# A change to a kernel

A Trainium2 kernel in Tile for eight cores. Each change is traced through the code before it is run; then its result is given, and at the end why.

## The inputs

From the reference program:

~~~python
kernel_name = 'mk_decoder_postln_d1_seqx_r8_d5aff5'
~~~

The reference program's inputs, by name, type and shape, before any split over the cores:

~~~text
x: bfloat16 [64, 64, 256]
ctx_2048: bfloat16 [64, 64, 256]
mask_1xSxS2_ff0: bfloat16 [1, 64, 64]
L0_attn_qkv: bfloat16 [256, 768]
L0_attn_o_proj: bfloat16 [256, 256]
L0_attn_gamma: bfloat16 [256]
L0_attn_beta: bfloat16 [256]
L0_xattn_Wq: bfloat16 [256, 2048]
L0_xattn_bq: bfloat16 [2048]
L0_xattn_Wk: bfloat16 [256, 512]
L0_xattn_bk: bfloat16 [512]
L0_xattn_Wv: bfloat16 [256, 512]
L0_xattn_bv: bfloat16 [512]
L0_xattn_Wo: bfloat16 [2048, 256]
L0_xattn_qn_w: bfloat16 [128]
L0_xattn_kn_w: bfloat16 [128]
L0_ffn_gate_w: bfloat16 [64, 256]
L0_ffn_gu_w: bfloat16 [64, 128, 256]
L0_ffn_dp_w: bfloat16 [64, 256, 64]
L0_ffn_sh_gate_w: bfloat16 [64, 256]
L0_ffn_sh_up_w: bfloat16 [64, 256]
L0_ffn_sh_down_w: bfloat16 [256, 64]
L0_ffn_sh_gate1_w: bfloat16 [1, 256]
~~~

## The kernel

This version passes the check below.

~~~python
import math
from contextlib import ExitStack
import concourse.bass as bass
from concourse import mybir
from concourse.kernels.custom_comms.mesh import tile_mesh_allgather_device
F32 = mybir.dt.float32
BF = mybir.dt.bfloat16
I32 = mybir.dt.int32
ALU = mybir.AluOpType
AF = mybir.ActivationFunctionType
AX = mybir.AxisListType
GROUPS = [list(range(8))]
SH = ("core_a", "core_b", "hbm")
NT = 4
def input_shard_spec():
    return {
        "x": (SH, None, None),
        "ctx_2048": (SH, None, None),
        "L0_ffn_gu_w": (None, SH, None),
        "L0_ffn_dp_w": (None, SH, None),
    }
def interleave(*gens):
    gens = list(gens)
    while gens:
        for g in list(gens):
            if next(g, "end") == "end":
                gens.remove(g)
def lock(*gens, skew=0):
    live = dict(enumerate(gens))
    step = 0
    while live:
        w = 0
        for t in list(live):
            if step >= t * skew:
                r = next(live[t], "end")
                if r == "end":
                    del live[t]
                else:
                    w += r or 0
        step += 1
        yield w
def chain(*gens):
    for g in gens:
        yield from g
def run(main, *fillers):
    for _ in main:
        for g, n in fillers:
            for _ in range(n):
                next(g, None)
def kernel(tc, ins, outs):
    nc = tc.nc
    out = outs[0]
    V, S, G, T = nc.vector, nc.scalar, nc.gpsimd, nc.tensor
    with ExitStack() as st:
        sb = st.enter_context(tc.sbuf_pool(name="const", bufs=1))
        wk = st.enter_context(tc.sbuf_pool(name="work", bufs=2))
        w4 = st.enter_context(tc.sbuf_pool(name="work4", bufs=4))
        w1 = st.enter_context(tc.sbuf_pool(name="work1", bufs=1))
        wb = st.enter_context(tc.sbuf_pool(name="big", bufs=6))
        wa = st.enter_context(tc.sbuf_pool(name="big2", bufs=2))
        wm = st.enter_context(tc.sbuf_pool(name="mid", bufs=5))
        psT = st.enter_context(tc.psum_pool(name="psT", bufs=1))
        psA = st.enter_context(tc.psum_pool(name="psA", bufs=3))
        psG = st.enter_context(tc.psum_pool(name="psG", bufs=3))
        psO = st.enter_context(tc.psum_pool(name="psO", bufs=1))
        S.preload_act_table_set("natural_log_exp_and_others")
        tpb = psT.tile([128, 2, 512], BF, name="tpb")
        tpn = [0]
        def tp_tile(shape):
            tpn[0] += 1
            n = math.prod(shape[1:])
            ap = tpb[0:shape[0], tpn[0] % 2, 0:n]
            return ap.rearrange("p (a b) -> p a b", a=shape[1]) if len(shape) == 3 else ap
        def load(name, shape, src, eng=None, dt=BF):
            t = sb.tile(shape, dt, name=name)
            (eng or nc.sync).dma_start(out=t[:], in_=src)
            return t
        xf = ins["x"].rearrange("b s h -> (b s) h")
        x_sb = load("x_sb", [128, NT, 256], xf.rearrange("(t p) h -> p t h", p=128))
        rows = sb.tile([6, 128], BF, name="rows")
        S.dma_start(out=rows[0:2, :], in_=ins["L0_attn_gamma"].rearrange("(k p) -> k p", p=128))
        S.dma_start(out=rows[2:4, :], in_=ins["L0_attn_beta"].rearrange("(k p) -> k p", p=128))
        qkv = load("qkv", [128, 2, 768], ins["L0_attn_qkv"].rearrange("(k p) n -> p k n", p=128))
        ctx = load("ctx", [128, NT, 256], ins["ctx_2048"].rearrange("b s h -> (b s) h").rearrange("(t p) h -> p t h", p=128))
        rows2 = sb.tile([4, 128], BF, name="rows2")
        S.dma_start(out=rows2[0:1, :], in_=ins["L0_xattn_qn_w"][:].unsqueeze(0))
        S.dma_start(out=rows2[1:2, :], in_=ins["L0_xattn_kn_w"][:].unsqueeze(0))
        S.dma_start(out=rows2[2:4, :], in_=ins["L0_ffn_sh_gate1_w"].rearrange("o (k p) -> (o k) p", p=128))
        Wk = load("Wk", [128, 2, 512], ins["L0_xattn_Wk"].rearrange("(k p) n -> p k n", p=128))
        brow = sb.tile([128, 3072], BF, name="brow")
        V.memset(brow[:], 0.0)
        G.dma_start(out=brow[0:1, 2048:2560], in_=ins["L0_xattn_bk"][:].unsqueeze(0))
        G.dma_start(out=brow[0:1, 2560:3072], in_=ins["L0_xattn_bv"][:].unsqueeze(0))
        G.dma_start(out=brow[0:1, 0:2048], in_=ins["L0_xattn_bq"][:].unsqueeze(0))
        msk = sb.tile([128, 64], BF, name="msk")
        for i in range(2):
            G.dma_start(out=msk[i * 64:(i + 1) * 64, :], in_=ins["mask_1xSxS2_ff0"][0])
        Wv = load("Wv", [128, 2, 512], ins["L0_xattn_Wv"].rearrange("(k p) n -> p k n", p=128))
        wo1 = load("wo1", [128, 2, 256], ins["L0_attn_o_proj"].rearrange("(k p) n -> p k n", p=128))
        gun = w1.tile([128, 8, 256], BF, name="gun")
        dpn = w1.tile([128, 32, 64], BF, name="dpn")
        gv = ins["L0_ffn_gu_w"].rearrange("e (q j) h -> j e q h", j=2)
        for j in range(2):
            nc.sync.dma_start(out=gun[j * 64:(j + 1) * 64, :, :], in_=gv[j])
        Wq = w1.tile([128, 2, 2048], BF, name="Wq", tag="wqe")
        nc.sync.dma_start(out=Wq[:], in_=ins["L0_xattn_Wq"].rearrange("(k p) n -> p k n", p=128))
        for j in range(2):
            nc.sync.dma_start(out=dpn[j * 64:(j + 1) * 64, :, :], in_=ins["L0_ffn_dp_w"][:, :, :])
        Wo = load("Wo", [128, 16, 256], ins["L0_xattn_Wo"].rearrange("(k p) n -> p k n", p=128))
        gwn = load("gwn", [64, 256], ins["L0_ffn_gate_w"][:, :])
        shn = sb.tile([128, 256], BF, name="shn")
        nc.sync.dma_start(out=shn[0:64, :], in_=ins["L0_ffn_sh_gate_w"][:, :])
        nc.sync.dma_start(out=shn[64:128, :], in_=ins["L0_ffn_sh_up_w"][:, :])
        shd = load("shd", [128, 2, 64], ins["L0_ffn_sh_down_w"].rearrange("(k p) i -> p k i", k=2))
        ident = sb.tile([128, 128], BF, name="ident")
        G.memset(ident[:], 0.0)
        G.affine_select(out=ident[:], in_=ident[:], compare_op=ALU.not_equal, fill=1.0, base=0,
                        pattern=[[-1, 128]], channel_multiplier=1)
        cm = sb.tile([128, 128], F32, name="cm")
        G.memset(cm[:], 0.0)
        G.affine_select(out=cm[:], in_=cm[:], compare_op=ALU.is_ge, fill=-1e30, base=0,
                        pattern=[[-1, 128]], channel_multiplier=1)
        G.affine_select(out=cm[:, 0:64], in_=cm[:, 0:64], compare_op=ALU.is_ge, fill=-1e30, base=63,
                        pattern=[[0, 64]], channel_multiplier=-1)
        ones = sb.tile([128, 1], BF, name="ones")
        V.memset(ones[:], 1.0)
        orow = sb.tile([128, 128], BF, name="orow")
        V.memset(orow[:], 1.0)
        e5 = sb.tile([128, 1], F32, name="e5")
        V.memset(e5[:], 1e-5)
        e6 = sb.tile([128, 1], F32, name="e6")
        V.memset(e6[:], 1e-6)
        mhalf = sb.tile([128, 4], F32, name="mhalf")
        V.memset(mhalf[:], -0.5)
        grp = {"kind": None, "prev": [], "cur": []}
        def act(kind, *a, **kw):
            i = S.activation(*a, **kw).ins
            if kind != grp["kind"]:
                grp["kind"], grp["prev"], grp["cur"] = kind, grp["cur"], []
            grp["cur"].append(i)
            for p in grp["prev"]:
                tc.add_manual_dep(i, p.name, mybir.DependencyInfo(mybir.DependencyClass.NoSync,
                                                                  mybir.DependencyReason.DATA), reason="act table group")
        def rstd_of(dst, var, eps, scale=1.0):
            act("E", dst, var, AF.Ln, bias=eps[:], scale=scale)
            act("E", dst, dst, AF.Exp, scale=-0.5)
        def pow_rstd(x, n, sfx=""):
            rs = w4.tile([128, n], F32, name=f"pw{n}{sfx}")
            G.tensor_tensor(out=rs[:], in0=x, in1=mhalf[:, 0:n], op=ALU.pow)
            return rs
        def ln_stats(y, table=False, sfx=""):
            stt = w4.tile([128, 6], F32, name="bnst" + sfx)
            V.bn_stats(out=stt[:], in_=y)
            mv = w4.tile([128, 2], F32, name="bnmv" + sfx)
            V.bn_aggr(out=mv[:], in_=stt[:])
            if not table:
                V.tensor_scalar(out=mv[:, 1:2], in0=mv[:, 1:2], scalar1=1e-5, scalar2=None, op0=ALU.add)
                return mv, pow_rstd(mv[:, 1:2], 1, sfx)
            rs = w4.tile([128, 1], F32, name="bnrs" + sfx)
            rstd_of(rs[:], mv[:, 1:2], e5)
            return mv, rs
        def ln_apply(eng, dst, y, mv, rs):
            eng.tensor_scalar(out=dst, in0=y, scalar1=mv[:, 0:1], scalar2=rs[:], op0=ALU.subtract, op1=ALU.mult)
        tpp = tp_tile([128, 6])
        T.transpose(tpp[:], rows[:], ident[0:6, 0:6])
        prA = sb.tile([128, 6], F32, name="prA")
        V.tensor_copy(out=prA[:, 0:4], in_=tpp[:, 0:4])
        gam = [prA[:, k:k + 1] for k in range(2)]
        bet = [prA[:, 2 + k:3 + k] for k in range(2)]
        xnT = sb.tile([128, 2, 512], BF, name="xnT")
        x2x = w1.tile([128, NT, 256], BF, name="x2x")
        qk1 = w1.tile([128, 4, 512], BF, name="qk1")
        v1 = sb.tile([128, NT, 256], BF, name="v1")
        def ring(t, kind, shape, dt):
            if t >= 2:
                return psG.tile(shape, dt, name="gu", tag="gu")
            return tp_tile(shape) if kind == "tp" else psA.tile(shape, dt, name=kind, tag=kind)
        def self_pre(t):
            xn = wk.tile([128, 256], BF, name="xn")
            mv, rs = ln_stats(x_sb[:, t, :], t < 2, "f" if t > 1 else "")
            ln_apply(V, xn[:], x_sb[:, t, :], mv, rs)
            G.tensor_tensor(out=x2x[:, t, :], in0=x_sb[:, t, :], in1=x_sb[:, t, :], op=ALU.add)
            yield
            tp = ring(t, "tp", [128, 2, 128], BF)
            for k in range(2):
                T.transpose(tp[:, k, :], xn[:, k * 128:(k + 1) * 128], ident[:])
            for k in range(2):
                V.tensor_scalar(out=xnT[:, k, t * 128:(t + 1) * 128], in0=tp[:, k, :], scalar1=gam[k],
                                scalar2=bet[k], op0=ALU.mult, op1=ALU.add)
            yield
        def self_proj(P):
            cs = slice(P * 256, P * 256 + 256)
            for m in range(2):
                ps = ring(2 * P, "mm", [128, 2, 256], F32)
                for n in range(2):
                    for k in range(2):
                        T.matmul(ps[:, n, :], lhsT=qkv[:, k, (m * 2 + n) * 128:(m * 2 + n + 1) * 128],
                                 rhs=xnT[:, k, cs], start=k == 0, stop=k == 1)
                S.copy(qk1[:, 2 * m:2 * m + 2, cs], ps[:])
            yield
            ps = ring(2 * P, "mm", [128, 2, 256], F32)
            for u in range(2):
                t = P * 2 + u
                for k in range(2):
                    T.matmul(ps[:, u, :], lhsT=xnT[:, k, t * 128:(t + 1) * 128],
                             rhs=qkv[:, k, 512:768], start=k == 0, stop=k == 1)
            S.copy(v1[:, P * 2:P * 2 + 2, :], ps[:])
            yield
        x1f = sb.tile([128, NT, 256], F32, name="x1f")
        x1 = sb.tile([128, NT, 256], BF, name="x1")
        x2 = x1f
        x2T = sb.tile([128, 2, 512], BF, name="x2T")
        WT = sb.tile([128, 512], BF, name="WT")
        sg = sb.tile([128, NT], F32, name="sg")
        def self_tile(t):
            ts = slice(t * 128, (t + 1) * 128)
            sps = ring(t, "mm", [128, 128], F32)
            for k in range(2):
                T.matmul(sps[:], lhsT=qk1[:, k, ts], rhs=qk1[:, 2 + k, ts], start=k == 0, stop=k == 1)
            ssb = wk.tile([128, 128], F32, name="ssb")
            V.scalar_tensor_tensor(out=ssb[:], in0=sps[:], scalar=1.0 / 16, in1=cm[:], op0=ALU.mult, op1=ALU.add)
            mx = w4.tile([128, 1], F32, name="mx1")
            V.tensor_reduce(out=mx[:], in_=ssb[:], axis=AX.X, op=ALU.max, negate=True)
            yield
            p1 = wk.tile([128, 128], BF, name="p1")
            sm = w4.tile([128, 1], F32, name="sm1")
            act("E", p1[:], ssb[:], AF.Exp, bias=mx[:], accum_out=sm[:])
            V.reciprocal(out=sm[:], in_=sm[:])
            tp = ring(t, "tp", [128, 128], BF)
            T.transpose(tp[:], p1[:], ident[:])
            pT = wk.tile([128, 128], BF, name="pT1")
            V.tensor_copy(out=pT[:], in_=tp[:])
            yield
            aps = ring(t, "mm", [128, 2, 128], F32)
            for k in range(2):
                T.matmul(aps[:, k, :], lhsT=v1[:, t, k * 128:(k + 1) * 128], rhs=pT[:], start=True, stop=True)
            aT = wk.tile([128, 2, 128], BF, name="aT1")
            S.copy(aT[:], aps[:])
            yield
            ops = ring(t, "mm", [128, 256], F32)
            for k in range(2):
                T.matmul(ops[:], lhsT=aT[:, k, :], rhs=wo1[:, k, :], start=k == 0, stop=k == 1)
            y = wk.tile([128, 256], F32, name="yf")
            V.scalar_tensor_tensor(out=y[:], in0=ops[:], scalar=sm[:], in1=x2x[:, t, :], op0=ALU.mult, op1=ALU.add)
            mv, rs = ln_stats(y[:], t < 2, "f" if t > 1 else "")
            ln_apply(V, x1[:, t, :], y[:], mv, rs)
            ln_apply(V, x1f[:, t, :], y[:], mv, rs)
            yield
        tpp = tp_tile([128, 4])
        T.transpose(tpp[:], rows2[:], ident[0:4, 0:4])
        prB = sb.tile([128, 4], F32, name="prB")
        V.tensor_copy(out=prB[:], in_=tpp[:])
        wqk = sb.tile([128, 1], F32, name="wqk")
        V.tensor_tensor(out=wqk[:], in0=prB[:, 0:1], in1=prB[:, 1:2], op=ALU.mult)
        guT = sb.tile([128, 8, 2048], BF, name="guT")
        dpT = sb.tile([128, 8, 1024], BF, name="dpT")
        def expert_weights():
            gul = w1.tile([128, 2, 8, 128], BF, name="gul")
            for k in range(2):
                for h in range(2):
                    tp = psO.tile([128, 4, 128], BF, name="mo", tag="mo")
                    for q in range(4):
                        T.transpose(tp[:, q, :], gun[:, h * 4 + q, k * 128:(k + 1) * 128], ident[:])
                    S.copy(gul[:, k, h * 4:h * 4 + 4], tp[:])
                    yield
            tile_mesh_allgather_device(tc, guT[:], gul[:].rearrange("p k q e -> p (k q e)"), "R p f -> S p R f",
                                       replica_groups=GROUPS)
            dpl = w1.tile([128, 32, 32], BF, name="dpl")
            for j in range(2):
                js = slice(j * 64, (j + 1) * 64)
                G.tensor_copy(out=dpl[js], in_=dpn[js].rearrange("p h (q j) -> p j q h", j=2)[:, j])
            tile_mesh_allgather_device(tc, dpT[:], dpl[:].rearrange("p q h -> p (q h)"), "R p f -> S p R f",
                                       replica_groups=GROUPS)
            yield
        guv = guT[:].rearrange("p r (k q e) -> p r k q e", k=2, q=8)
        dpv = dpT[:].rearrange("p r (q h) -> p q r h", q=32)
        ctxT = sb.tile([128, 2, 512], BF, name="ctxT")
        kT = sb.tile([128, 4, 512], BF, name="kT")
        v2 = sb.tile([128, NT, 512], BF, name="v2")
        def kv_tile(t):
            ts = slice(t * 128, (t + 1) * 128)
            tp = psG.tile([128, 2, 128], BF, name="gu", tag="gu")
            for k in range(2):
                T.transpose(tp[:, k, :], ctx[:, t, k * 128:(k + 1) * 128], ident[:])
            V.tensor_copy(out=ctxT[:, :, ts], in_=tp[:])
            yield
            ps = psG.tile([128, 4, 128], F32, name="gu", tag="gu")
            psf = ps[:].rearrange("p k d -> p (k d)")
            T.matmul(psf, lhsT=orow[:], rhs=brow[:, 2048:2560], start=True, stop=False)
            for k in range(2):
                T.matmul(psf, lhsT=ctxT[:, k, ts], rhs=Wk[:, k, :], start=False, stop=k == 1)
            ksq = wk.tile([128, 4, 128], BF, name="ksq")
            S.activation(ksq[:], ps[:], AF.Square)
            kss = w4.tile([128, 4], F32, name="kss")
            V.tensor_reduce(out=kss[:], in_=ksq[:], axis=AX.X, op=ALU.add)
            V.tensor_scalar(out=kss[:], in0=kss[:], scalar1=128e-6, scalar2=None, op0=ALU.add)
            kss = pow_rstd(kss[:], 4)
            kn = wk.tile([128, 4, 128], BF, name="kn")
            V.tensor_tensor(out=kn[:], in0=ps[:], in1=kss[:].unsqueeze(2).to_broadcast([128, 4, 128]), op=ALU.mult)
            yield
            tp = psG.tile([128, 4, 128], BF, name="gu", tag="gu")
            for k in range(4):
                T.transpose(tp[:, k, :], kn[:, k, :], ident[:])
            S.activation(kT[:, :, ts], tp[:], AF.Copy, scale=wqk[:])
            ps = psG.tile([128, 512], F32, name="gu", tag="gu")
            T.matmul(ps[:], lhsT=orow[:], rhs=brow[:, 2560:3072], start=True, stop=False)
            for k in range(2):
                T.matmul(ps[:], lhsT=ctxT[:, k, ts], rhs=Wv[:, k, :], start=False, stop=k == 1)
            S.copy(v2[:, t, :], ps[:])
            yield
        gwT = sb.tile([128, 2, 65], BF, name="gwT")
        shT = sb.tile([128, 2, 128], BF, name="shT")
        sdT = sb.tile([64, 2, 128], BF, name="sdT")
        def small_weights():
            tp = psO.tile([128, 2, 64], BF, name="mo", tag="mo")
            for k in range(2):
                T.transpose(tp[:, k, :], gwn[:, k * 128:(k + 1) * 128], ident[0:64, 0:64])
            V.tensor_copy(out=gwT[:, :, 0:64], in_=tp[:])
            V.tensor_copy(out=gwT[:, :, 64], in_=prB[:, 2:4])
            tp = psO.tile([128, 2, 128], BF, name="mo", tag="mo")
            for k in range(2):
                T.transpose(tp[:, k, :], shn[:, k * 128:(k + 1) * 128], ident[:])
            V.tensor_copy(out=shT[:], in_=tp[:])
            sps = psO.tile([64, 2, 128], BF, name="mo", tag="mo")
            for k in range(2):
                T.transpose(sps[:, k, :], shd[:, k, :], ident[:])
            V.tensor_copy(out=sdT[:], in_=sps[:])
            yield
        def cross_tile(t):
            def early(shape):
                return (psA if t < 2 else psG).tile(shape, F32, name="mm", tag="mm" if t < 2 else "gu")
            tp = tp_tile([128, 2, 128]) if t < 2 else psG.tile([128, 2, 128], BF, name="gu", tag="gu")
            for k in range(2):
                T.transpose(tp[:, k, :], x1[:, t, k * 128:(k + 1) * 128], ident[:])
            x1T = wk.tile([128, 2, 128], BF, name="x1T")
            V.tensor_copy(out=x1T[:], in_=tp[:])
            yield 0.5
            qT = wb.tile([128, 2, 16, 64], BF, name="qT", tag="b")
            sq = wb.tile([128, 2, 16, 64], BF, name="sq", tag="b")
            for g in range(4):
                ps = early([128, 4, 128])
                for h in range(4):
                    hh = slice((g * 4 + h) * 128, (g * 4 + h + 1) * 128)
                    T.matmul(ps[:, h, :], lhsT=brow[:, hh], rhs=orow[:], start=True, stop=False)
                    for k in range(2):
                        T.matmul(ps[:, h, :], lhsT=Wq[:, k, hh], rhs=x1T[:, k, :], start=False, stop=k == 1)
                qs = qT[:, :, g * 4:(g + 1) * 4, :]
                S.copy(qs.rearrange("p b h s -> p h b s"), ps[:].rearrange("p h (b s) -> p h b s", b=2))
                (V if g else G).tensor_tensor(out=sq[:, :, g * 4:(g + 1) * 4, :], in0=qs, in1=qs, op=ALU.mult)
                if g % 2:
                    yield 1.0
            ss = early([128, 8, 2])
            for j in range(8):
                for b in range(2):
                    T.matmul(ss[:, j, b:b + 1], lhsT=sq[:, b, 2 * j:2 * j + 2, :].rearrange("p h s -> p (h s)"),
                             rhs=ones[:], start=True, stop=True)
            rq = w4.tile([128, 16], F32, name="rq")
            rstd_of(rq[:], ss[:].rearrange("p j b -> p (j b)"), e6, 1.0 / 128)
            yield 1.0
            s2 = wb.tile([128, 16, 64], F32, name="s2", tag="b")
            for hf in range(2):
                ps = psA.tile([128, 8, 64], F32, name="mm", tag="mm")
                for jj in range(4):
                    j = hf * 4 + jj
                    for b in range(2):
                        T.matmul(ps[:, jj * 2 + b, :],
                                 lhsT=qT[:, b, 2 * j:2 * j + 2, :].rearrange("p h s -> p (h s)"),
                                 rhs=kT[:, j // 2, t * 128 + b * 64:t * 128 + b * 64 + 64], start=True, stop=True)
                h8 = slice(hf * 8, hf * 8 + 8)
                V.tensor_tensor(out=s2[:, h8, :], in0=ps[:],
                                in1=rq[:, h8].unsqueeze(2).to_broadcast([128, 8, 64]), op=ALU.mult)
                G.tensor_tensor(out=s2[:, h8, :], in0=s2[:, h8, :],
                                in1=msk[:].unsqueeze(1).to_broadcast([128, 8, 64]), op=ALU.add)
                yield 1.0
            mx = w4.tile([128, 16], F32, name="mx2")
            p = wm.tile([128, 16, 64], BF, name="p2", tag="m")
            sm = w4.tile([128, 16], F32, name="sm2")
            pT = wm.tile([128, 8, 128], BF, name="pT2", tag="m")
            for hf in range(2):
                h8 = slice(hf * 8, hf * 8 + 8)
                V.tensor_reduce(out=mx[:, h8], in_=s2[:, h8, :], axis=AX.X, op=ALU.max, negate=t < 2 and hf == 1)
                if t > 1 or hf == 0:
                    V.tensor_tensor(out=s2[:, h8, :], in0=s2[:, h8, :],
                                    in1=mx[:, h8].unsqueeze(2).to_broadcast([128, 8, 64]), op=ALU.subtract)
                yield 1.5
            act("E", p[:, 0:8, :], s2[:, 0:8, :], AF.Exp)
            if t > 1:
                act("E", p[:, 8:16, :], s2[:, 8:16, :], AF.Exp)
            else:
                for i in range(8, 16):
                    act("E", p[:, i, :], s2[:, i, :], AF.Exp, bias=mx[:, i:i + 1])
            yield 0.0
            for hf in range(2):
                h8 = slice(hf * 8, hf * 8 + 8)
                V.tensor_reduce(out=sm[:, h8], in_=p[:, h8, :], axis=AX.X, op=ALU.add)
                V.reciprocal(out=sm[:, h8], in_=sm[:, h8])
                G.tensor_tensor(out=p[:, h8, :], in0=p[:, h8, :],
                                in1=sm[:, h8].unsqueeze(2).to_broadcast([128, 8, 64]), op=ALU.mult)
            yield 1.5
            for hf in range(2):
                tp = tp_tile([128, 4, 128])
                for jj in range(4):
                    j = hf * 4 + jj
                    T.transpose(tp[:, jj, :], p[:, 2 * j:2 * j + 2, :].rearrange("p b e -> p (b e)"), ident[:])
                S.copy(pT[:, hf * 4:hf * 4 + 4, :], tp[:])
            yield 1.0
            aT = wa.tile([128, 16, 128], BF, name="aT2", tag="a")
            for kp in range(2):
                pss = [psA.tile([128, 2, 256], F32, name="mm", tag="mm") for b in range(2)]
                for kk in range(2):
                    kv = kp * 2 + kk
                    for b in range(2):
                        T.matmul(pss[b][:, kk, :], lhsT=v2[b * 64:b * 64 + 64, t, kv * 128:(kv + 1) * 128],
                                 rhs=pT[b * 64:b * 64 + 64, 2 * kv:2 * kv + 2, :].rearrange("p j c -> p (j c)"),
                                 start=True, stop=True)
                for b in range(2):
                    o = aT[:, kp * 8:kp * 8 + 8, b * 64:b * 64 + 64]
                    i = pss[b][:].rearrange("p k (h s) -> p (k h) s", s=64)
                    S.copy(o, i)
            yield 1.0
            ops = psA.tile([128, 256], F32, name="mm", tag="mm")
            for h in range(16):
                T.matmul(ops[:], lhsT=aT[:, h, :], rhs=Wo[:, h, :], start=h == 0, stop=h == 15)
            y = wk.tile([128, 256], F32, name="y")
            V.tensor_tensor(out=y[:], in0=ops[:], in1=x1f[:, t, :], op=ALU.add)
            mv, rs = ln_stats(y[:])
            x2b = wk.tile([128, 256], BF, name="x2b")
            ln_apply(V, x2b[:], y[:], mv, rs)
            ln_apply(V, x2[:, t, :], y[:], mv, rs)
            yield 1.5
            ts = slice(t * 128, (t + 1) * 128)
            tp = tp_tile([128, 2, 128])
            for k in range(2):
                T.transpose(tp[:, k, :], x2b[:, k * 128:(k + 1) * 128], ident[:])
            V.tensor_copy(out=x2T[:, :, ts], in_=tp[:])
            lps = psA.tile([128, 65], F32, name="mm", tag="mm")
            for k in range(2):
                T.matmul(lps[:], lhsT=x2T[:, k, ts], rhs=gwT[:, k, :], start=k == 0, stop=k == 1)
            lg = wk.tile([128, 65], F32, name="lg")
            V.tensor_copy(out=lg[:], in_=lps[:])
            yield 0.5
            m8 = w4.tile([128, 8], F32, name="m8")
            V.max(out=m8[:], in_=lg[:, 0:64])
            zap = wk.tile([128, 64], F32, name="zap")
            V.match_replace(out=zap[:], in_to_replace=m8[:], in_values=lg[:, 0:64], imm_value=-1e30)
            V.tensor_tensor(out=zap[:], in0=zap[:], in1=lg[:, 0:64], op=ALU.not_equal)
            nm = w4.tile([128, 1], F32, name="nm")
            de = wk.tile([128, 64], F32, name="de")
            sgt = sg[:, t:t + 1]
            if t < 2:
                V.tensor_scalar(out=nm[:], in0=m8[:, 0:1], scalar1=-1.0, scalar2=None, op0=ALU.mult)
                act("E", de[:], lg[:, 0:64], AF.Exp, bias=nm[:])
                V.tensor_scalar(out=sgt, in0=lg[:, 64:65], scalar1=-80.0, scalar2=None, op0=ALU.max)
                act("E", sgt, sgt, AF.Exp, scale=-1.0)
                V.tensor_scalar(out=sgt, in0=sgt, scalar1=1.0, scalar2=None, op0=ALU.add)
                V.reciprocal(out=sgt, in_=sgt)
            else:
                V.tensor_scalar(out=nm[:], in0=m8[:, 0:1], scalar1=-0.5, scalar2=None, op0=ALU.mult)
                th = wk.tile([128, 65], F32, name="ee")
                act("S", th[:, 0:64], lg[:, 0:64], AF.Tanh, bias=nm[:], scale=0.5)
                act("S", th[:, 64:65], lg[:, 64:65], AF.Tanh, scale=0.5)
                V.tensor_scalar(out=sgt, in0=th[:, 64:65], scalar1=0.5, scalar2=0.5, op0=ALU.mult, op1=ALU.add)
                V.tensor_scalar(out=de[:], in0=th[:, 0:64], scalar1=-1.0, scalar2=1.0, op0=ALU.mult, op1=ALU.add)
                V.reciprocal(out=de[:], in_=de[:])
                V.scalar_tensor_tensor(out=de[:], in0=th[:, 0:64], scalar=1.0, in1=de[:], op0=ALU.add, op1=ALU.mult)
            V.tensor_tensor(out=de[:], in0=de[:], in1=zap[:], op=ALU.mult)
            s8 = w4.tile([128, 1], F32, name="s8")
            V.tensor_reduce(out=s8[:], in_=de[:], axis=AX.X, op=ALU.add)
            V.reciprocal(out=s8[:], in_=s8[:])
            w = wk.tile([128, 2, 64], BF, name="w")
            V.tensor_scalar(out=w[:], in0=de[:].unsqueeze(1).to_broadcast([128, 2, 64]), scalar1=s8[:],
                            scalar2=None, op0=ALU.mult)
            yield 1.0
            tp = tp_tile([128, 128])
            T.transpose(tp[:], w[:].rearrange("p j e -> p (j e)"), ident[:])
            V.tensor_copy(out=WT[:, ts], in_=tp[:])
            yield 0.5
        outv = out.rearrange("b s h -> (b s) h").rearrange("(r t p) h -> p r t h", r=8, t=NT)
        def moe(t0, nt):
            hs = slice(t0 * 128, (t0 + nt) * 128)
            N = nt * 128
            nq = 2 // nt
            st = {}
            def gu_tile(n, shape=(128, 2, 256)):
                if t0 and n % 5 > 1:
                    return psA.tile(list(shape), F32, name="gu", tag="mm")
                return psG.tile(list(shape), F32, name="gu", tag="gu")
            def shared():
                gus = gu_tile(0, (64, 2, N))
                for g in range(2):
                    for k in range(2):
                        T.matmul(gus[:, g, :], lhsT=shT[:, k, g * 64:(g + 1) * 64], rhs=x2T[:, k, hs],
                                 start=k == 0, stop=k == 1)
                ssl = wk.tile([64, N], BF, name="ssl")
                act("S", ssl[:], gus[:, 0, :], AF.Silu)
                sit = wk.tile([64, N], BF, name="sit")
                V.tensor_tensor(out=sit[:], in0=gus[:, 1, :], in1=ssl[:], op=ALU.mult)
                st["ysh"] = ysh = w1.tile([128, nt, 256], F32, name=f"ysh{t0}")
                ps = gu_tile(1, (128, nt, 256))
                for u in range(nt):
                    T.matmul(ps[:, u, :], lhsT=sit[:, u * 128:(u + 1) * 128], rhs=sdT[:].rearrange("p k h -> p (k h)"),
                             start=True, stop=True)
                for u in range(nt):
                    V.scalar_tensor_tensor(out=ysh[:, u, :], in0=ps[:, u, :], scalar=sg[:, t0 + u:t0 + u + 1],
                                           in1=x2[:, t0 + u, :], op0=ALU.mult, op1=ALU.add)
                yield
            def experts():
                st["ops"] = ops = psO.tile([128, nt, 8, 32], F32, name="mo", tag="mo")
                for n in range(32 // nq):
                    gu = gu_tile(n, (128, 2, nq, N))
                    for j in range(nq):
                        q = n * nq + j
                        for g in range(2):
                            for k in range(2):
                                T.matmul(gu[:, g, j, :], lhsT=guv[:, g * 4 + q // 8, k, q % 8, :], rhs=x2T[:, k, hs],
                                         start=k == 0, stop=k == 1)
                    sl = w4.tile([128, nq, N], BF, name="sl")
                    act("S", sl[:], gu[:, 0], AF.Silu)
                    sw = w4.tile([128, nq, N], BF, name="sw")
                    (V if t0 or n % 4 == 3 else G).tensor_tensor(out=sw[:], in0=sl[:], op=ALU.mult,
                                                            in1=WT[:, hs].unsqueeze(1).to_broadcast([128, nq, N]))
                    it = w4.tile([128, nq, N], BF, name="it")
                    V.tensor_tensor(out=it[:], in0=gu[:, 1], in1=sw[:], op=ALU.mult)
                    for j in range(nq):
                        q = n * nq + j
                        for u in range(nt):
                            T.matmul(ops[:, u], lhsT=it[:, j, u * 128:(u + 1) * 128], rhs=dpv[:, q],
                                     start=q == 0 and u == 0, stop=q == 31, skip_group_check=True)
                    yield
            def end():
                ops, ysh = st["ops"], st["ysh"]
                ob = w1.tile([128, nt, 256], BF, name=f"ob{t0}")
                for u in range(nt):
                    y = wk.tile([128, 256], F32, name="y")
                    V.tensor_tensor(out=y[:], in0=ops[:, u].rearrange("p r h -> p (r h)"), in1=ysh[:, u, :], op=ALU.add)
                    mv, rs = ln_stats(y[:])
                    ln_apply(V, ob[:, u, :], y[:], mv, rs)
                for u in range(nt):
                    every = (wa if t0 < 2 else wb).tile([128, 8, 256], BF, name="every", tag="a" if t0 < 2 else "b")
                    tile_mesh_allgather_device(tc, every[:], ob[:, u, :], "R p f -> S p R f", replica_groups=GROUPS)
                    nc.sync.dma_start(out=outv[:, :, t0 + u, :], in_=every[:])
                yield
            return shared(), experts(), end()
        pairs = [(0, 1), (2, 3)]
        def front(P):
            a, b = pairs[P]
            yield from lock(self_pre(a), self_pre(b))
            yield from self_proj(P)
            yield from lock(self_tile(a), self_tile(b))
        def kvs(P):
            a, b = pairs[P]
            yield from lock(kv_tile(a), kv_tile(b))
        def trace(g, n=None):
            while n is None or n > 0:
                if next(g, "end") == "end":
                    return
                n = n - 1 if n else n
        run(front(0), (kvs(0), 1))
        trace(expert_weights())
        trace(small_weights())
        c0 = lock(cross_tile(0), cross_tile(1), skew=1)
        c1 = lock(cross_tile(2), cross_tile(3), skew=1)
        fill = chain(kvs(1), front(1))
        for _ in range(7):
            next(c0)
            trace(fill, 2)
        trace(fill)
        shA, moA, endA = moe(0, 2)
        shB, moB, endB = moe(2, 1)
        shC, moC, endC = moe(3, 1)
        m0 = chain(shA, moA)
        trace(c0)
        trace(c1, 5)
        for _ in range(3):
            trace(m0, 4)
            trace(c1, 1)
        trace(c1, 2)
        for _ in c1:
            trace(m0, 3)
        trace(m0)
        trace(shB)
        trace(moB, 2)
        trace(endA)
        trace(moB)
        trace(shC)
        trace(moC, 2)
        trace(endB)
        trace(moC)
        trace(endC)
~~~

## The check

Each version is built for the chip and then run in the instruction-level simulator with its race detector on. The run must end, and the outputs must be finite and agree with the reference within bounds. A version can fail by a data race, a semaphore race, a deadlock, NaN or inf, wrong values, a read of memory that it has not written, or a refusal by the build. The simulator fills memory that was never written with NaN and refuses most reads of bytes that still belong to an earlier tile. Tile gives a tile its slot at its first write; tiles of one tag take their slots in the order in which the code first writes them, while other ready work may be reordered; a deadlock over slots is found when the kernel is built.

## Change 1, to the kernel above

~~~diff
--- before.py
+++ after.py
@@ -555,16 +555,16 @@
                 if next(g, "end") == "end":
                     return
                 n = n - 1 if n else n
-        run(front(0), (kvs(0), 1))
-        trace(expert_weights())
-        trace(small_weights())
+        run(front(0), (front(1), 1))
+        fill = chain(kvs(0), kvs(1))
         c0 = lock(cross_tile(0), cross_tile(1), skew=1)
         c1 = lock(cross_tile(2), cross_tile(3), skew=1)
-        fill = chain(kvs(1), front(1))
-        for _ in range(7):
+        for _ in range(6):
             next(c0)
-            trace(fill, 2)
+            trace(fill, 1)
         trace(fill)
+        late = chain(expert_weights(), small_weights())
+        trace(late)
         shA, moA, endA = moe(0, 2)
         shB, moB, endB = moe(2, 1)
         shC, moC, endC = moe(3, 1)
~~~

### Trace

1. The diff, hunk by hunk (there is one hunk, at the tail).
 - `run(front(0), (front(1), 1))` replaces the `kvs(0)` filler. It touches tags `xn`, `ssb`, `p1`, `pT1`, `aT1`, `yf` (bufs 2), psA `mm` and psG `gu`.
 - `fill` becomes `chain(kvs(0), kvs(1))`, so `kT`, `v2` and `ctxT` are written later.
 - The `c0` loop becomes 6 trips, one `fill` step each, then a full drain.
 - `expert_weights()` and `small_weights()` move after that drain. They touch psO `mo`, `guT`, `dpT`, `gwT`, `shT`, `sdT`.

2. Does `front(1)` finish inside `run`? `lock` gives one yield per step plus a last one in which both generators end. `self_pre` has 2 yields, giving 3; `self_proj` gives 2; `self_tile` has 4 yields, giving 5. Total 10 for each front. Ten `next` calls therefore carry `front(1)` through its last real step (the ninth) and the empty tenth. `x1` and `x1f` for tiles 2 and 3 are written before `c1` starts.

3. Four tiles now share tags of two slots. On `xn`, the code order is xn0, xn1, xn2, xn3, and xn2's first write precedes, in the code, the transposes that read xn0. Is there a cycle? Those transposes need xn0, `ident` and a half of `tpb`. Tiles 2 and 3 go to psG by `if t >= 2`, so `tpb` does not involve them. The transposes can be scheduled while xn2 waits; then the slot frees.

4. The same question on the other tags.
 - ssb2 waits for the Exp reading ssb0, in front(0)'s next step; that needs p1_0, first of its tag.
 - pT1_2 waits for the `aps` matmuls of tile 0, which need `v1` for P=0 and psA only.
 - aT1_2 waits for the `ops` matmuls of tile 0.
 - p1 and `yf` are consumed in the step that writes them.
 - `mx1` and `sm1` have four slots for four tiles.
 - The statistics use suffix "f" for tiles 2 and 3.

 Tiles 0 and 1 never come after 2 or 3 in any of these tags, so their chain waits on nothing of `front(1)`. All the arrows point one way.

5. psG has three slots. `front(1)` takes tp2, tp3, then three projection tiles, then `sps`, tp, `aps`, `ops` for each tile. Each is read by copies or vector work in the segment that fills it. Those readers may wait for tile 0 or 1 slots (pT1, aT1), which step 4 shows resolve. The `kvs` tiles come later in `gu` order.

6. Is `kT` read before it is written? Trips of `c0`, each followed by one `fill` step:
 - Trip 1: tile 0 `x1T`; fill writes `ctxT` for 0 and 1.
 - Trip 2: tile 0 q groups 0,1 and tile 1 `x1T`; fill computes `kn`.
 - Trip 3: tile 0 q groups 2,3; fill writes `kT[:, :, ts]` and `v2[:, t, :]` for 0 and 1.
 - Trip 4: tile 0 `ss`; fill takes the empty last yield of `kvs(0)`.
 - Trip 5: tile 0's first `s2` half reads `kT` columns 0:128, written at trip 3; fill starts `kvs(1)`.
 - Trip 6: tile 1 reads columns 128:256, also from trip 3.

 The margin is two trips. `trace(fill)` then finishes tiles 2 and 3 before `c1`. `v2` is read only in segment 12.

7. Tag `b` has six slots: qT0, sq0, qT1, sq1, s2_0, s2_1 fill them exactly, and the next request is qT2, after all of `c0`. `ksq` and `kn` have two slots; kn2 follows the code's reads of kn0.

8. Late weights: `gwT` is first read at `lps`, segment 14 of `cross_tile`, while only six segments have been traced. `guT`, `dpT`, `shT`, `sdT` are first read in `moe`. `prB` and `wqk` are written earlier at top level. psO still sees expert, small, then `moe`, each tile evacuated at once. The two gathers keep their relative order, alike on all cores; the allgather's body is not printed.

9. `act` manual edges: all of the fronts and `c0` use kind "E" and the first "S" still comes in `c1` or `moe`, so no new edge points backwards. `kv_tile` calls Square and Copy outside the grouping; the Trainium skill says cheap functions such as copy sit in every set, and table loads are inserted where needed.

10. Space and shapes are unchanged; no operand is new. The riskiest new access is tile 0's read of `kT` at trip 5, closed by the `S.activation(kT[:, :, ts], ...)` traced at trip 3. The two-slot tags with four tiles in flight are second, closed by the one-way waits. No fault was found; the forecast is a pass.

Verdict before the run: it passes the check (chance of passing: 88 in 100).

### Result

The version passed the check.

## Why change 1 passed

A near version read memory that it had not written, or went out of bounds:

~~~text
concourse.bass_interp.WorkerFailure: Worker process crashed during simulation: 1 (exit code 1), 2 (exit code 1), 3 (exit code 1), 4 (exit code 1), 5 (exit code 1), 6 (exit code 1), 7 (exit code 1), 8 (exit code 1)
Worker 1 raised RuntimeError: Attempt to read data for sbuf tensor kT_216 (id: 45) accessed memory that's uninitialized
(The other workers' errors are in this exception's `raised`, and on stderr.)
~~~

From that version to this one:

~~~diff
--- before.py
+++ after.py
@@ -563,4 +563,5 @@
             next(c0)
             trace(fill, 1)
+        trace(fill)
         late = chain(expert_weights(), small_weights())
         trace(late)
~~~

The riskiest place is the added drain. In `fill = chain(kvs(0), kvs(1))` each `kvs` takes four `next` calls: three that work, since `kv_tile` has three yields, and an empty one in which `lock` sees both generators end. Six trips of `trace(fill, 1)` therefore use all four of `kvs(0)` and only two of `kvs(1)`, which write `ctxT` and `kn` for tiles 2 and 3. The third call, which holds `S.activation(kT[:, :, ts], tp[:], AF.Copy, scale=wqk[:])` and the write of `v2[:, t, :]`, runs only in the line `trace(fill)`.

The near version lacks that line and advances `fill` nowhere else. Its `kT` columns 256:512 are never written, yet `c1` reads them in `rhs=kT[:, j // 2, t * 128 + b * 64:t * 128 + b * 64 + 64]`. This fits "sbuf tensor kT_216 (id: 45) accessed memory that's uninitialized"; the message names only the tensor, and the columns follow from the count, since columns 0:256 are written at trip 3.

The rule comes from the code: a generator emits only what it is advanced through. For tiles 0 and 1, `kT` is written at trip 3 and first read at trip 5. Postponing the weights is harmless, as `gwT` is first read in segment 14 and `guT` in `moe`.

On a chip. No chip run of this version is shown, and a pass in the simulator leaves that open.

The trace in hindsight. Step 6 decided it: its trip table puts `kT` for tiles 0 and 1 at trip 3 against a first read at trip 5, and "`trace(fill)` then finishes tiles 2 and 3 before `c1`" is the line whose absence broke the near version. One clause of step 8 is false: "each tile evacuated at once" holds for the expert and small weights, but `ops` of `moe` stays in psO `mo` through all the expert matmuls and is read only in `end`; the change does not touch that order, so the forecast stands. Recounted: ten calls per front, four per `kvs`, six `b` slots, `v2` read in segment 12, `lps` in segment 14. Step 8 leaves the allgather's body open as not printed, and the pass settles that moving the gathers later did no harm in the simulator. It also settles steps 3 to 5: four tiles in flight over two-slot tags built without a cycle.

To carry over. When a change re-paces generators that emit a kernel, count the `next` calls each one needs, the empty last one included, and check that the paced calls or a later full drain emit every write before its first reader.
